# A change to a kernel

A Trainium2 kernel in raw Bass. Each change is traced through the code before it is run; then its result is given, and at the end why.

## The inputs

From the reference program:

~~~python
kernel_name = 'mk_gnn_resnorm_d4_gnn_r16_d47cf1'
~~~

The reference program's inputs, by name, type and shape:

~~~text
x: float32 [6250, 64]
src: int32 [106250]
dst: int32 [106250]
edge_type_16: int32 [106250]
edge_type_8: int32 [106250]
L0_gnn_weight: float32 [16, 64, 64]
L1_gnn_beta: float32 [1]
L2_gnn_W_l: float32 [64, 384]
L2_gnn_W_r: float32 [64, 384]
L2_gnn_att: float32 [6, 64]
L2_gnn_bias: float32 [64]
L3_gnn_W: float32 [2, 64, 64]
L3_gnn_coeff: float32 [8, 2]
L3_gnn_h_bias: float32 [64]
L3_gnn_loop_weight: float32 [64, 64]
~~~

## The kernel

This version passes the check below. Parts that the changes do not touch are left out, as marked.

~~~python
import math
from contextlib import ExitStack
import concourse.bass as bass
from concourse import mybir
P = 128
D = 64
N = 6250
NL = 49
NN = P * NL
E = 106250
NC = 832
EP = P * NC
CH = 16
NCH = NC // CH
# ... lines 15 to 17 left out
H = 6
HW = H * 65
RW = HW + H
# ... lines 21 to 23 left out
NG = NL // GN
# ... lines 25 to 29 left out
N0 = 8
RA = 4
LAM, ALP = 1.0507009873554805, 1.6732632423543772
HF = ((1999, 8), (1361, 9), (1733, 7), (1117, 10), (1871, 6), (1553, 9))
TWINS = [(a_, b_) for a_ in range(len(HF)) for b_ in range(a_)]
NPR = len(TWINS)
class Chain:
# ... lines 37 to 41 left out
    def hold(self):
        if self.n:
            self.e.wait_ge(self.sem, self.n)
    def then(self, make):
        self.hold()
        self.up(make())
def gathered_before(L, b):
# ... lines 49 to 55 stand in the diff
def pairs_of(l0, n):
    return [(l0 + i, min(2, n - i), i // 2) for i in range(0, n, 2)]
def build(nc, x, src, dst, et16, et8, w0, beta, wl, wr, att, bias2, w3, coeff, hbias, loopw, out):
# ... lines 59 to 63 left out
    AX = mybir.AxisListType.X
# ... lines 65 to 68 left out
    s0 = dram("s0", (EP + 1, D))
    s1 = dram("s1", (EP + 1, 66))
    s2 = dram("s2", (EP + 1, RW))
# ... lines 72 to 77 left out
    with ExitStack() as ctx:
        names = ["tu", "m3", "e8", "ata", "att", "ao", "ab", "ae", "am", "ap", "ar", "at", "ax", "bad", "bb", "edges", "f1", "f2", "fin", "fina", "flag", "fr",
                 "i0", "init", "kn", "lp", "ma", "mp", "mv", "n0", "n1", "n3", "na", "oe", "of", "ofo", "or", "orl", "ot",
# ... lines 81 to 89 left out
        S = {n: ctx.enter_context(nc.semaphore("k_" + n)) for n in names}
# ... lines 91 to 98 left out
        X = sb("X", [P, NL, D])
        R = sb("R", [P, NL, D])
        I0 = R[:].rearrange("p l d -> p (l d)")[:, 0:NC].bitcast(I32)
        W0 = R[:].rearrange("p l d -> p (l d)")[:, NC:NC + 2 * R0 * D]
        ident = sb("ident", [P, P])
# ... lines 104 to 111 left out
        CTn = sb("CTn", [P, P])
        En = sb("En", [P, P])
# ... lines 114 to 136 left out
        zrow = sb("zrow", [1, RW])
        zr1 = sb("zr1", [1, 66])
        ARENA = 38400
        AR = sb("AR", [P, ARENA])
# ... lines 141 to 151 left out
        PS = [ctx.enter_context(nc.psum_tensor(f"ps{i}", [P, 512], F32)) for i in range(8)]
        def load(e, o, i, sem):
            e.dma_start(o, i, allow_slow_non_contiguous=True).then_inc(S[sem], 16)
# ... lines 155 to 160 left out
        def chunk_view(st, c):
            return st[0:EP, :].rearrange("(p j) d -> p j d", j=NC)[:, c * CH:(c + 1) * CH, :].rearrange("p j d -> p (j d)")
        def columns_view(st, at, n):
            return st[0:EP, :].rearrange("(p j) d -> p j d", j=NC)[:, at:at + n, :].rearrange("p j d -> p (j d)")
# ... lines 165 to 250 left out
        def resort_g(e, k):
            g.iota(IO, [[1, NN]], base=0, channel_multiplier=0).then_inc(S[f"f{min(k, 1)}io"], 1)
# ... lines 253 to 267 left out
        def masks_v(e, c, k):
# ... lines 269 to 278 left out
            v.tensor_scalar(dg[:, 1, :], ident[:], df_, None, op0=ALU.mult).then_inc(S[f"rv{min(k, 1)}"], 1)
# ... lines 280 to 301 left out
        def hist_v(e, c, k, ch):
# ... lines 303 to 308 left out
            v.tensor_tensor(ohh, bc(dhi[:, ch * CH:(ch + 1) * CH].unsqueeze(2), [P, CH, 98]),
                            bc(hip.unsqueeze(1), [P, CH, 98]), ALU.is_equal).then_inc(S[f"hoh{min(k, 1)}"], 1)
            v.tensor_tensor(ohl, bc(dlo[:, ch * CH:(ch + 1) * CH].unsqueeze(2), [P, CH, 64]),
                            bc(lop.unsqueeze(1), [P, CH, 64]), ALU.is_equal).then_inc(S[f"hoh{min(k, 1)}"], 1)
# ... lines 313 to 323 left out
        def carries_v(e, c):
            c.hold()
            v.tensor_scalar(ramps, ident[:], pf, None, op0=ALU.mult).then_inc(S["tl"], 1)
# ... lines 327 to 336 left out
        def carried_v(e, tl, q, row):
            v.tensor_tensor(tl[:, q, :].rearrange("p (l d) -> p l d", l=GN),
                            bc(LOH[:, q * GN:(q + 1) * GN].unsqueeze(2), [P, GN, D]),
                            bc(row.unsqueeze(1), [P, GN, D]), ALU.mult).then_inc(S["tl"], 1)
# ... lines 341 to 403 left out
        def lin_at(c, j):
            return 16 * c + j
# ... lines 406 to 408 left out
        def linear_chunk_g(e, tab, idx, c):
            b = c % N0
            buf = ring0(c)
            if c >= N0:
                e.wait_ge(S[f"s_{b}"], 16 * (c // N0))
                e.wait_ge(S["lin0"], lin_at(c - N0 + 1, 0))
# ... lines 415 to 417 left out
        def linear_chunk_v(e, c):
# ... lines 419 to 421 left out
            else:
                e.wait_ge(S[f"g_{c % N0}"], 16 * CH * (c // N0 + 1) - (16 * CH // 2 if c == NCH - 1 else 0))
            for j in range(CH):
                if c == 0 and j == 0:
                    continue
                if c == NCH - 1 and j == CH // 2:
                    e.wait_ge(S["late"], 16 * CH // 2)
                if c or j > 1:
                    e.wait_ge(S["lin0"], lin_at(c, j) - 1)
# ... lines 431 to 433 left out
        def linear_chunk_y(e, st, c):
            n = CH // 2 if c == NCH - 1 else CH
            for j in range(0, CH, n):
                e.wait_ge(S["lin0"], lin_at(c, j + n - 1))
# ... lines 438 to 458 left out
        def raw_spread_v(e, c):
# ... lines 460 to 462 left out
            v.tensor_tensor(Z0[:, c % 2, :].rearrange("p (j a d) -> p j a d", j=CH, a=RA),
                            bc(ring0(c).unsqueeze(2), [P, CH, RA, D]),
                            bc(oa0[:, c * CH:(c + 1) * CH, :].unsqueeze(3), [P, CH, RA, D]), ALU.mult).then_inc(S["rz"], 1)
# ... lines 466 to 495 left out
        def raw_out(u, b):
            c, q = divmod(u, 4)
            for h in range(2):
                at = 4 * q + 2 * h
                yield (ring0(c)[:, at:at + 2, :], PS[YB[u % 2][h]][:].rearrange("p (j b d) -> p j b d", j=2, b=RA)[:, :, b, :],
                       bc(mb0[:, c * CH + at:c * CH + at + 2, b].unsqueeze(2), [P, 2, D]))
# ... lines 502 to 505 left out
        def raw_pick_v(e, u):
            e.wait_ge(S["ry"], u + 1)
            e.wait_ge(S["rb"], 2 * (u + 1))
            for b in range(1, RA):
                for h, (o, y, m_) in enumerate(raw_out(u, b)):
                    if b > 1:
# ... lines 512 to 520 stand in the diff
                gather(nb[:, i, :], st[:], endi[:, q * GN + i:q * GN + i + 1], f"nod_{q % 2}")
        def norm_v(e, c, y, o, stat, n=GN):
            sh = [P, n, D]
            mu, rs, sq = mus[:, 0:n], rss[:, 0:n], sqs[:, 0:n, :]
            c.then(lambda: v.reduce_sum(mu, y, AX))
            c.then(lambda: v.tensor_scalar(mu, mu, 1.0 / D, None, op0=ALU.mult))
            c.then(lambda: v.tensor_tensor(y, y, bc(mu.unsqueeze(2), sh), ALU.subtract))
            c.then(lambda: v.tensor_tensor(sq, y, y, ALU.mult))
            c.then(lambda: v.reduce_sum(rs, sq, AX))
# ... lines 530 to 532 left out
            c.then(lambda: v.tensor_tensor(o, y, bc(rs.unsqueeze(2), sh), ALU.mult))
# ... lines 534 to 536 left out
        xv = X[:].rearrange("p l d -> p (l d)")
        y0v = y0.rearrange("(p l r) d -> p (l r d)", l=NL, r=R0)
        RT0 = R0 * D
        def y0_turn_t(e, u):
# ... lines 541 to 543 left out
            for l, w, i in pairs_of(l0, n):
                m = t.transpose(PS[2 + u % 2][0:w * D, i * P:(i + 1) * P], xv[:, l * D:(l + w) * D], ident[:])
            m.then_inc(S["y0t"], 1)
        def y0_turn_v(e, u):
            l0, n = batches[u]
            rows, hi = (P, n // 2 * P) if n > 1 else (D, P)
# ... lines 550 to 553 left out
            v.tensor_copy(xtt[0:rows, u % 2, 0:hi], PS[2 + u % 2][0:rows, 0:hi]).then_inc(S["y0x"], 1)
# ... lines 555 to 562 left out
        def y0_products_t(e, u):
            e.wait_ge(S["y0x"], u + 1)
            for k, w, i, o, hf, y in y0_parts(u):
                rows, at = slice(0, w * D), hf * RT0
# ... lines 567 to 583 left out
        zz = R
        NG0 = arena(23400, 2, GN * D)
        TL0 = arena(24400, NG, GN * D)
        K0 = 18
        def carried0_t(e, q):
            if q == 0:
                e.wait_ge(S["rv0"], 5)
            e.wait_ge(S["tl"], 2 + q)
            t.matmul(PS[q][:, 0:GN * D], KH[:], TL0[:, q, :], start=True, stop=True).then_inc(S["pmd"], 1)
        def nodes0_v(e, q):
            nb = NG0[:, q % 2, :].rearrange("p (l d) -> p l d", l=GN)
# ... lines 595 to 610 left out
        def to_edges_g(q, rows, sem):
            for l in range(q * GN, (q + 1) * GN):
                scatter(xd, rows[:, l, :], stai[:, l:l + 1], sem)
# ... lines 614 to 651 left out
        def soft1(e, c, i):
# ... lines 653 to 682 left out
            else:
                if c >= 3:
                    e.wait_ge(S[f"s_{c % 3}"], stored_before(1, c % 3) + 16 * (c // 3))
# ... lines 686 to 694 left out
        def px1(e, c):
# ... lines 696 to 699 left out
            if c >= 3:
                e.wait_ge(S[f"s_{c % 3}"], stored_before(1, c % 3) + 16 * (c // 3))
            v.tensor_tensor(Sv[:, :, 0:D], Gv[:, :, 0:D], bc(pe_.unsqueeze(2), [P, CH, D]), ALU.mult).then_inc(S["p1"], 1)
            v.tensor_copy(Sv[:, :, D], pe_).then_inc(S["p1"], 1)
        def step1(e, c, j):
# ... lines 705 to 710 left out
            if c or j > 1:
                e.wait_ge(S["t1"], 16 * c + j - 1)
            v.scalar_tensor_tensor(out=Sv[:, j, 0:65], in0=Sv[:, j - 1, 0:65] if j else Sp[:, CH - 1, 0:65],
                                   scalar=gf[:, c * CH + j:c * CH + j + 1] if j else pf1[:, c % 2, CH:CH + 1],
                                   in1=Sv[:, j, 0:65], op0=ALU.mult, op1=ALU.add).then_inc(S["t1"], 1)
# ... lines 716 to 736 left out
        def layer1_g(e):
            e.wait_ge(S["xt"], 16 * NG)
# ... lines 739 to 741 left out
        def layer1_y(e):
            for c in range(3):
                x1_chunk(e, c)
            for c in range(NCH):
                if c + 3 < NCH:
                    x1_chunk(e, c + 3)
                e.wait_ge(S["t1"], 16 * c + 15)
                e.wait_ge(S["q1"], q1_at(c + 1))
                load(e, chunk_view(s1, c), S1[:, c % 3, :], f"s_{c % 3}")
        def mend_tiles(heads, base):
            aw = heads * 65
            o, tiles = base, []
            for shape in ((aw + heads,), (heads, P), (heads, P), (aw,), (heads,), (heads,), (heads,), (heads,), (heads,)):
                tiles.append(arena(o, *shape))
                n = 1
                for k in shape:
# ... lines 758 to 781 stand in the diff
                            ALU.mult).then_inc(S["mv"], 1)
            mr = fr[:, aw:aw + heads]
            e.wait_ge(S["rowg"], 16 * L)
            e.wait_ge(S["mv"], (L - 1) * 5 + heads + 2)
            c.then(lambda: v.tensor_tensor(Mx, mr, mc, ALU.max))
            c.hold()
            v.tensor_tensor(w1, mr, Mx, ALU.subtract).then_inc(S["mv"], 1)
            v.tensor_tensor(w2, mc, Mx, ALU.subtract).then_inc(S["mv"], 1)
            frv = fr[:, 0:aw].rearrange("p (h d) -> p h d", h=heads)
            tv = Ts.rearrange("p (h d) -> p h d", h=heads)
            e.wait_ge(S["ma"], 3 * L)
            c.up(v.tensor_tensor(frv, frv, bc(w1.unsqueeze(2), [P, heads, 65]), ALU.mult))
            e.wait_ge(S["mp"], 2 * L)
            c.up(v.tensor_tensor(tv, PS[2][:, 0:aw].rearrange("p (h d) -> p h d", h=heads),
                                 bc(w2.unsqueeze(2), [P, heads, 65]), ALU.mult))
            c.then(lambda: v.tensor_tensor(frv, frv, tv, ALU.add))
            c.hold()
            v.tensor_copy(mr, Mx).then_inc(S["fr"], 1)
        def mend_soft_t(e, L, heads, base):
            aw = heads * 65
            fr, dgm, mk, Ts = mend_tiles(heads, base)[0:4]
            e.wait_ge(S["mv"], (L - 1) * 5 + heads)
            for i in range((heads + 2) // 3):
                k_ = min(3, heads - 3 * i)
                m = t.matmul(PS[i][:, 0:k_ * P], ones[:], dgm[:, 3 * i:3 * i + k_, :].rearrange("p a b -> p (a b)"),
                             start=True, stop=True)
            m.then_inc(S["mp"], 1)
            e.wait_ge(S["mv"], (L - 1) * 5 + heads + 2)
            t.matmul(PS[2][:, 0:aw], Cq[:], Ts, start=True, stop=True).then_inc(S["mp"], 1)
        def mend_soft_a(e, L, heads, base):
            fr, dgm, mk, Ts, mseg, mc, Mx, w1, w2 = mend_tiles(heads, base)
            e.wait_ge(S["mv"], (L - 1) * 5 + heads + 1)
            s.activation(mseg, mseg, ACT.Exp).then_inc(S["ma"], 1)
            e.wait_ge(S["mv"], (L - 1) * 5 + heads + 4)
            s.activation(w1, w1, ACT.Exp).then_inc(S["ma"], 1)
            s.activation(w2, w2, ACT.Exp).then_inc(S["ma"], 1)
        def mend_soft_g(e, L, st, heads, base, nbuf):
            fr = mend_tiles(heads, base)[0]
            stored_all(e, L, nbuf)
            gather(fr, st[:], fixg[:], "rowg")
            e.wait_ge(S["fr"], L)
            scatter(st[:], fr, fixs[:], "rows")
        NG1 = arena(23400, 2, GN * 66)
# ... lines 825 to 830 left out
        K1 = 12
        T1 = S1[:, (NCH - 1) % 3, :].rearrange("p (j d) -> p j d", j=CH)[:, CH - 1, :]
        def nodes1_v(e, q):
            nb = NG1[:, q % 2, :].rearrange("p (l d) -> p l d", l=GN)
# ... lines 835 to 842 left out
        def own_t_t(e, q):
            e.wait_ge(S["n1"], K1 * (q + 1))
# ... lines 845 to 849 left out
        def own_t_a(e, q):
# ... lines 851 to 854 left out
            for rows, lo, hi in ((P, 0, 3 * P), (D, 3 * P, 4 * P)):
                s.copy(xq[0:rows, q % 2, lo:hi], PS[q % 2][0:rows, lo:hi]).then_inc(S["ox"], 1)
# ... lines 857 to 897 left out
        def own_r_v(e, u):
# ... lines 899 to 903 left out
            v.reduce_sum(es[:, cols, :], view, AX).then_inc(S["or"], 1)
        XS = arena(0, NX, CH * P)
        XB2 = arena(10240, 3, CH * D)
        S2 = arena(13312, 2, CH * RW)
# ... lines 908 to 913 left out
        Bf = Bb[:, 0:H * CH].rearrange("p (h j) -> p h j", h=H)
        pf2 = arena(37216, 2, H * (CH + 1))
        pw2 = PS[5][:, 0:H * (CH + 1)]
# ... lines 917 to 922 stand in the diff
        def s2v(c):
            return S2[:, c % 2, :].rearrange("p (j d) -> p j d", j=CH)
        def p2v(c):
# ... lines 926 to 1002 left out
        def pf_t(e, c):
            e.wait_ge(S["ae"], c + 1)
            if c:
                e.wait_ge(S["q2"], q2_at(c - 1) + (5 if c > 1 else 4))
            for i in range(4):
                m = t.transpose(PS[7][:, i * P:(i + 1) * P], ETs[:, i * P:(i + 1) * P], ident[:])
            m.then_inc(S["pf"], 1)
# ... lines 1010 to 1012 left out
        def chunk2_t(e, c):
            for q in range(NGR):
                u = c * NGR + q
# ... lines 1016 to 1029 stand in the diff
                if c:
                    pe_a(e, c - 1)
                return
            if i == 17:
                if c:
                    pf_a(e, c - 1)
                return
            u = c * NGR + q
            if k == 0:
# ... lines 1039 to 1045 stand in the diff
            if c == 0 and i in (1, 5):
                return
            n = q2_at(c) + (i - 1 if c == 0 and i else i)
            if n:
                e.wait_ge(S["q2"], n)
            if i == 0:
                e.wait_ge(S["ab"], c + 1)
                e.wait_ge(S["bb"], 1)
                if c:
                    e.wait_ge(S["am"], c)
                m = v.tensor_copy(Bf[:, :, 1:CH], bc(Bn[:, c * CH + 1:(c + 1) * CH].unsqueeze(1), [P, H, CH - 1]))
            elif i == 1:
                m = v.scalar_tensor_tensor(out=eb[:, :, 0], in0=Sp[:, CH - 1, HW:], scalar=Bn[:, c * CH:c * CH + 1],
                                           in1=eb[:, :, 0], op0=ALU.add, op1=ALU.max)
            elif i == 2:
                m = v.tensor_tensor_scan(mf2.rearrange("p h j -> p (h j)"), Bf.rearrange("p h j -> p (h j)"),
                                         eb.rearrange("p h j -> p (h j)"), -BIG, ALU.add, ALU.max)
            elif i == 3:
                m = v.tensor_tensor_scan(mb2.rearrange("p h j -> p (h j)")[:, ::-1], Bb[:, 1:][:, ::-1],
                                         mf2.rearrange("p h j -> p (h j)")[:, ::-1], -BIG, ALU.add, ALU.max)
            elif i == 4:
                m = v.tensor_tensor(p2v(c).rearrange("p h (q i) -> p h q i", q=4), logits,
                                    mb2.rearrange("p h (q i) -> p h q i", q=4), ALU.subtract)
# ... lines 1069 to 1072 left out
        def exp2_a(e, c):
# ... lines 1074 to 1079 left out
            if c >= 2:
                e.wait_ge(S[f"s_{c % 2}"], stored_before(2, c % 2) + 16 * (c // 2))
            if c >= 2:
                e.wait_ge(S["p2"], 5 * (c - 1))
            s.copy(s2v(c)[:, :, HW:].rearrange("p j h -> p h j"), mb2).then_inc(S["am"], 1)
        def px2(e, c):
# ... lines 1086 to 1088 left out
            if c:
                pq = pw2[:, H * CH:H * CH + H]
                e.wait_ge(S["t2"], 16 * c - 1)
                v.tensor_tensor(tmp2, s2v(c - 1)[:, CH - 1, 0:HW].rearrange("p (h d) -> p h d", h=H),
                                bc(pq.unsqueeze(2), [P, H, 65]), ALU.mult).then_inc(S["p2"], 1)
            if c >= 2:
                e.wait_ge(S[f"s_{c % 2}"], stored_before(2, c % 2) + 16 * (c // 2))
            for h in range(HV):
                v.tensor_tensor(Sv[:, :, h * 65:h * 65 + D], xsv(c)[:, :, 0:D],
                                bc(pe_[:, h, :].unsqueeze(2), [P, CH, D]), ALU.mult).then_inc(S["p2"], 1)
        def px2_a(e, c, i):
            Sv, pe_ = s2v(c), p2v(c)
            if i == 0:
                if c >= 2:
                    e.wait_ge(S[f"s_{c % 2}"], stored_before(2, c % 2) + 16 * (c // 2))
# ... lines 1104 to 1111 left out
        def step2(e, c, j):
# ... lines 1113 to 1118 left out
            if c or j > 1:
                e.wait_ge(S["t2"], 16 * c + j - 1)
# ... lines 1121 to 1126 left out
            m.then_inc(S["t2"], 1)
        def layer2_v(e):
            vc.hold()
# ... lines 1130 to 1136 left out
            for c in range(NCH):
                for j in range(CH):
                    if c + 4 < NCH:
                        fill2(e, c + 4, j)
# ... lines 1141 to 1146 stand in the diff
            for c in range(2):
                for i in A_ORDER:
                    chunk2_a(e, c, i)
            exp2_a(e, 0)
            at = 0
            for n, i in enumerate(A_ORDER):
# ... lines 1153 to 1156 left out
            for c in range(NCH - 1):
                if c == NCH - 3:
                    for ch in range(3):
                        pm_a(e, NCH * NGR - 1, ch)
                exp2_a(e, c + 1)
                at = 0
# ... lines 1163 to 1169 stand in the diff
                        at += 1
        def layer2_t(e):
            for c in range(NCH):
# ... lines 1173 to 1177 left out
            pf_t(e, NCH - 1)
        def layer2_g(e):
            e.wait_ge(S["xt"], 16 * NG + 16 * NG)
# ... lines 1181 to 1183 left out
        def layer2_y(e):
            for c in range(3):
                x2_chunk(e, c)
            for c in range(3, 5):
                x2_chunk(e, c)
# ... lines 1189 to 1197 stand in the diff
        wv = arena(31100, 6, GN * H)
        O2 = arena(31400, 2, GN * D)
        O3 = arena(32300, GN, D)
# ... lines 1201 to 1204 left out
        def heads(x):
# ... lines 1206 to 1208 left out
        def head2_v(e, q):
            nb = sums2(q)
            sl = slice(q * GN, (q + 1) * GN)
            mm, w1, w3_ = heads(wv[:, 4, :]), heads(wv[:, q % 2, :]), heads(wv[:, 2 + q % 2, :])
            c = wvc
            e.wait_ge(S[f"nod_{q % 2}"], 2 * 16 * GN * len(range(q % 2, NG, 2)) + 16 * GN * (q // 2 + 1))
            c.then(lambda: v.tensor_tensor(mm, nb[:, :, HW:], es[:, sl, :], ALU.max))
            c.then(lambda: v.tensor_tensor(w1, nb[:, :, HW:], mm, ALU.subtract))
            c.up(v.tensor_tensor(w3_, es[:, sl, :], mm, ALU.subtract))
        def weighted_v(e, q):
            w1, w3_, dd = heads(wv[:, q % 2, :]), heads(wv[:, 2 + q % 2, :]), heads(wv[:, 5, :])
# ... lines 1220 to 1243 left out
        def head2_a(e, q):
            w1, w3_ = wv[:, q % 2, :], wv[:, 2 + q % 2, :]
            e.wait_ge(S["wv"], KW * q + 3)
            s.activation(w1, w1, ACT.Exp).then_inc(S["wva"], 1)
# ... lines 1248 to 1302 left out
        def norm2_v(e, q):
# ... lines 1304 to 1310 left out
            v.tensor_tensor(X[:, sl, :], o2, bc(rs.unsqueeze(2), [P, GN, D]), ALU.mult).then_inc(S["kn"], 1)
# ... lines 1312 to 1333 left out
        def basis_chunk_g(e, c):
# ... lines 1335 to 1338 left out
            for j in range(CH):
                gather(buf[:, j, :], xt3, Si[:, c * CH + j:c * CH + j + 1],
                       "late" if c == NCH - 1 and j >= CH // 2 else f"g_{b}")
        def basis_chunk_v(e, c):
# ... lines 1343 to 1345 left out
            m3c.then(lambda: v.tensor_tensor(OH3, bc(E8[:, c * CH:(c + 1) * CH].unsqueeze(2), [P, CH, R3]),
                                             bc(rel.unsqueeze(1), [P, CH, R3]), ALU.is_equal))
            m3c.then(lambda: v.tensor_tensor(PR3.rearrange("p b (j r) -> p b j r", r=R3),
                                             bc(OH3.unsqueeze(1), [P, NBS, CH, R3]),
                                             bc(cov.unsqueeze(2), [P, NBS, CH, R3]), ALU.mult))
            m3c.then(lambda: v.reduce_sum(CW3, PR3.rearrange("p b (j r) -> p b j r", r=R3), AX))
            n = CH // 2 if c == NCH - 1 else CH
            e.wait_ge(S[f"g_{b}"], gathered_before(3, b) + 16 * CH * (c // NBUF + 1) - 16 * (CH - n))
            if c >= 3:
                e.wait_ge(S[f"s_{c % 3}"], stored_before(3, c % 3) + 16 * (c // 3))
            for k in range(0, CH, n):
                if k:
                    e.wait_ge(S["late"], 16 * CH)
                m3c.then(lambda: v.tensor_tensor(cur[:, k:k + n, :].rearrange("p j (b d) -> p j b d", b=NBS),
                                                 bc(buf[:, k:k + n, :].unsqueeze(2), [P, n, NBS, D]),
                                                 bc(CW3[:, :, k:k + n].rearrange("p b j -> p j b").unsqueeze(3), [P, n, NBS, D]),
                                                 ALU.mult))
                e.wait_ge(S["m3"], 4 * (c + 1) + (k > 0))
                for j in range(k, k + n):
# ... lines 1365 to 1371 stand in the diff
        def basis_chunk_y(e, c):
            n = CH // 2 if c == NCH - 1 else CH
            for j in range(0, CH, n):
                e.wait_ge(S["lin3"], lin_at(c, j + n - 1))
                load(e, columns_view(s3, c * CH + j, n), s3v(c)[:, j:j + n, :].rearrange("p j d -> p (j d)"), f"s_{c % 3}")
        def turn3_t(e, q):
            if q:
                e.wait_ge(S["xta"], 2 * q)
            for l, w, i in pairs_of(q * GN, GN):
                m = t.transpose(PS[3][0:w * D, i * P:(i + 1) * P], xv[:, l * D:(l + w) * D], ident[:])
            m.then_inc(S["xtt"], 1)
        def turn3_a(e, q):
# ... lines 1384 to 1386 left out
            for rows, lo, hi in ((P, 0, 3 * P), (D, 3 * P, 4 * P)):
                s.copy(xtl[0:rows, q % 2, lo:hi], PS[3][0:rows, lo:hi]).then_inc(S["xta"], 1)
# ... lines 1389 to 1397 left out
        def loop3_v(e, q):
            sl = slice(q * GN, (q + 1) * GN)
            e.wait_ge(S["lp"], q + 1)
            for hf, n in ((0, 4), (1, 3)):
                ps = PS[(4, 7)[hf]][:, 0:n * D].rearrange("p (l d) -> p l d", d=D)
                cols = slice(q * GN + hf, q * GN + hf + 2 * n - 1, 2)
                v.tensor_tensor(R[:, cols, :], X[:, cols, :], ps, ALU.add).then_inc(S["rl"], 1)
# ... lines 1405 to 1421 left out
        def last3_t(e):
            e.wait_ge(S["lin3"], NC - 1)
            t.transpose(PS[2][:, 0:P], Tl3, ident[:]).then_inc(S["pmd"], 1)
# ... lines 1425 to 1456 left out
        def nodes3_v(e, q):
            l0, n = G3[q]
            nb = H3[:, q % 2, 0:n * D].rearrange("p (l d) -> p l d", l=n)
# ... lines 1460 to 1468 left out
        def _(e):
# ... lines 1470 to 1510 left out
            for q in range(NG):
                sl = slice(q * GN, (q + 1) * GN)
                e.wait_ge(S["n0"], K0 * q + 16)
                load(e, rows_view(xt1, sl), xts[:, sl, :].rearrange("p l d -> p (l d)"), "xt")
            e.wait_ge(S["to"], 16 * NL)
            e.wait_ge(S["xt"], 16 * NG)
            e.wait_ge(S["flag"], 2)
            oneway = e.value_load(flag[0:1, 1:2])
# ... lines 1519 to 1525 left out
            for q in range(NG):
                sl = slice(q * GN, (q + 1) * GN)
                e.wait_ge(S["n1"], K1 * (q + 1))
                load(e, rows_view(xt2, sl), X[:, sl, :].rearrange("p l d -> p (l d)"), "xt")
            e.wait_ge(S["to"], 16 * NL + 16 * NL)
            e.wait_ge(S["xt"], 16 * NG + 16 * NG)
            e.wait_ge(S["or"], 2 * NG)
            oneway2 = e.value_load(flag[0:1, 1:2])
            with e.If(oneway2 != 0):
                exchange_y(e, 2)
            layer2_y(e)
            for q in range(NG):
                sl = slice(q * GN, (q + 1) * GN)
                e.wait_ge(S["kn"], q + 1)
                load(e, rows_view(xt3, sl), X[:, sl, :].rearrange("p l d -> p (l d)"), "xt")
            for c in range(NCH):
                basis_chunk_y(e, c)
            for q, (l0, n) in enumerate(G3):
                sl = slice(l0, l0 + n)
# ... lines 1545 to 1550 stand in the diff
            g.affine_select(out=ident[:], in_=ones[:], compare_op=ALU.is_equal, fill=0.0, base=0, pattern=[[-1, P]],
                            channel_multiplier=1).then_inc(S["pl"], 1)
            g.affine_select(out=lower[:], in_=ones[:], compare_op=ALU.is_gt, fill=0.0, base=0, pattern=[[1, P]],
                            channel_multiplier=-1).then_inc(S["pl"], 1)
            g.iota(hi98, [[1, 98]], base=0, channel_multiplier=0).then_inc(S["pl"], 1)
            g.iota(pidx, [[0, 1]], base=0, channel_multiplier=1).then_inc(S["pl"], 1)
            g.iota(lo64, [[1, 64]], base=0, channel_multiplier=0).then_inc(S["pl"], 1)
# ... lines 1558 to 1561 left out
            with e.If(unsorted != 0):
# ... lines 1563 to 1569 left out
            for c in range(1, FR):
                raw_chunk_g(e, c, f"g_{c}")
            for i in range(4):
# ... lines 1573 to 1621 stand in the diff
            for q in range(NG - 2):
                e.wait_ge(S["wv"], KW * (q + 1))
                node_gathers(2, q + 2, N2, s2)
            e.wait_ge(S["xt"], T0)
            for c in range(NCH):
                basis_chunk_g(e, c)
            stored_all(e, 3, 3)
# ... lines 1629 to 1633 left out
        def _(e):
            load(e, X[:], x.rearrange("(p l) d -> p l d", l=NL), "w0in")
# ... lines 1636 to 1645 left out
            for q in range(NG):
                e.wait_ge(S["n0"], K0 * q + 8)
                s.sqrt(rs, rs).then_inc(S["na"], 1)
                e.wait_ge(S["n0"], K0 * q + 13)
# ... lines 1650 to 1652 left out
            mend_soft_a(e, 1, 1, 14000)
            for q in range(NG):
                e.wait_ge(S["n1"], K1 * q + 10)
# ... lines 1656 to 1663 left out
            own_z_a(e, 2 * NG - 1)
            own_e_a(e, 2 * NG - 2)
            own_e_a(e, 2 * NG - 1)
# ... lines 1667 to 1673 stand in the diff
                    finish_a(e, q - 2)
                if q < NG:
                    weighted_a(e, q)
# ... lines 1677 to 1691 left out
        vc = Chain(None, S["v"])
        n0c, n1c, n3c = Chain(None, S["n0"]), Chain(None, S["n1"]), Chain(None, S["n3"])
        rc, xc = Chain(None, S["f0v"]), Chain(None, S["f1v"])
        wvc, fc, tuc, m3c = Chain(None, S["wv"]), Chain(None, S["fin"]), Chain(None, S["tu"]), Chain(None, S["m3"])
        def twin_v(e, i):
            if i < 4 * len(HF):
                tile_, of = (HS, Si) if i < 2 * len(HF) else (HD, Dd)
                k, second = divmod(i % (2 * len(HF)), 2)
                m_, k_ = HF[k]
# ... lines 1701 to 1714 left out
        def _(e):
# ... lines 1716 to 1721 left out
            v.memset(zrow[:], 0.0).then_inc(S["init"], 1)
            e.wait_ge(S["init"], 5)
            v.memset(zrow[0:1, HW:], -BIG).then_inc(S["init"], 1)
# ... lines 1725 to 1734 left out
            v.tensor_reduce(bad, scr, AX, ALU.max).then_inc(S["bad"], 1)
# ... lines 1736 to 1784 left out
            for c in range(FR, NCH):
# ... lines 1786 to 1789 left out
                if c == FR + 28:
                    vc.hold()
                    v.tensor_tensor(acc[:, 0:NPR], acc[:, 0:NPR], acc[:, 16:16 + NPR], ALU.subtract).then_inc(S["bad"], 1)
# ... lines 1793 to 1795 left out
                    vc.then(lambda: v.tensor_reduce(sm[:, 13:14], acc[:, 0:NPR], AX, ALU.max))
                    vc.then(lambda: v.tensor_scalar(sm[:, 13:14], sm[:, 13:14], 0.5, None, op0=ALU.is_gt))
                    vc.hold()
# ... lines 1799 to 1802 left out
            vc.hold()
# ... lines 1804 to 1808 left out
            n0c.hold()
            e.wait_ge(S["to"], 16 * NL)
            e.wait_ge(S["xt"], 16 * NG)
            e.wait_ge(S["flag"], 2)
            oneway = e.value_load(flag[0:1, 1:2])
# ... lines 1814 to 1819 stand in the diff
                v.memset(VP[(1 - hf) * D:(2 - hf) * D, hf, :], 0.0).then_inc(S["wpz"], 1)
                v.memset(xq[D:P, hf, 3 * P:4 * P], 0.0).then_inc(S["wpz"], 1)
            for q in range(NG):
# ... lines 1823 to 1828 left out
            n1c.hold()
            e.wait_ge(S["to"], 16 * NL + 16 * NL)
            e.wait_ge(S["xt"], 16 * NG + 16 * NG)
            e.wait_ge(S["or"], 2 * NG)
            oneway2 = e.value_load(flag[0:1, 1:2])
# ... lines 1834 to 1840 stand in the diff
                if q >= 2:
                    bias2_v(e, q - 2)
                if q < NG:
# ... lines 1844 to 1852 left out
            vc.hold()
# ... lines 1854 to 1861 left out
            vc.hold()
# ... lines 1863 to 1868 left out
        def _(e):
# ... lines 1870 to 1897 left out
            e.wait_ge(S["n0"], K0 * NG)
            e.wait_ge(S["to"], 16 * NL)
            e.wait_ge(S["xt"], 16 * NG)
            e.wait_ge(S["flag"], 2)
            oneway = e.value_load(flag[0:1, 1:2])
            with e.If(oneway != 0):
                exchange_t(e, 1)
            mend_soft_t(e, 1, 1, 14000)
# ... lines 1906 to 1916 left out
            e.wait_ge(S["to"], 16 * NL + 16 * NL)
            e.wait_ge(S["xt"], 16 * NG + 16 * NG)
            e.wait_ge(S["or"], 2 * NG)
            oneway2 = e.value_load(flag[0:1, 1:2])
# ... lines 1921 to 1927 stand in the diff
            e.wait_ge(S["kn"], NG)
            for q in range(NG):
                turn3_t(e, q)
# ... lines 1931 to 1936 left out
def kernel(**inputs):
# ... lines 1938 to 1942 left out
    for name in _INS:
# ... lines 1944 to 1946 left out
        elif name == "dst":
            a = np.concatenate([a, np.full((EP + NC - E,), N, a.dtype)])
        elif name == "src":
            a = np.concatenate([a, np.full((EP - E,), N, a.dtype)])
        elif name in ("edge_type_16", "edge_type_8"):
# ... lines 1952 to 1958 left out
~~~

## The check

Each version is built for the chip and then run in the instruction-level simulator with its race detector on. The run must end, and the outputs must be finite and agree with the reference within bounds. A version can fail by a data race, a semaphore race, a deadlock, NaN or inf, wrong values, a read of memory that it has not written, or a refusal by the build. The simulator fills memory that was never written with NaN and refuses most reads of bytes that still belong to an earlier tile.

## Change 1, to the kernel above

~~~diff
--- before.py
+++ after.py
@@ -49,7 +49,7 @@
     late = 16 * CH // 2 if L and b == (NCH - 1) % N0 else 0
     return sum(16 * CH // h * len(range(b // h, NCH, n)) for n, h in ((N0, 1), (4, 1), (NX, 2), (4, 1))[0:L] if b // h < n) - late
 def stored_before(L, b):
-    late = 16 if L and b == (NCH - 1) % N0 else 0
+    late = (16 if L and b == (NCH - 1) % N0 else 0) + (48 if L > 2 and b == (NCH - 1) % 2 else 0)
     return sum(16 * len(range(b, NCH, n)) for n in (N0, 3, 2, 3)[0:L] if b < n) + late
 def bc(a, shape):
     return a.broadcast_to(shape)
@@ -512,9 +512,9 @@
                         e.wait_ge(S["rc"], 6 * u + 2 * (b - 2) + h + 1)
                     v.copy_predicated(o, m_, y).then_inc(S["rc"], 1)
         def stored_all(e, L, n):
-            halves = 16 if L in (0, 3) else 0
+            more = (16, 0, 48, 16)[L]
             for b in range(n):
-                e.wait_ge(S[f"s_{b}"], stored_before(L, b) + 16 * len(range(b, NCH, n)) + (halves if b == (NCH - 1) % n else 0))
+                e.wait_ge(S[f"s_{b}"], stored_before(L, b) + 16 * len(range(b, NCH, n)) + (more if b == (NCH - 1) % n else 0))
         def node_gathers(L, q, NBt, st):
             nb = NBt[:, q % 2, :].rearrange("p (l d) -> p l d", l=GN)
             for i in range(GN):
@@ -758,24 +758,31 @@
                     n *= k
                 o += n
             return tiles
-        def mend_soft_v(e, c, L, Tl, heads, base):
+        def mend_max_v(e, c, L, Tl, heads, base, i):
             aw = heads * 65
             fr, dgm, mk, Ts, mseg, mc, Mx, w1, w2 = mend_tiles(heads, base)
             ml = Tl[:, aw:aw + heads]
             nb = (heads + 2) // 3
+            if i < heads:
+                v.tensor_scalar(dgm[:, i, :], ident[:], ml[:, i:i + 1], None, op0=ALU.mult).then_inc(S["mv"], 1)
+                return
+            if i == heads:
+                e.wait_ge(S["mv"], (L - 1) * 5 + heads)
+                e.wait_ge(S["mp"], 2 * L - 1)
+            i, (msk, res) = (i - heads, (En, mseg)) if i <= heads + nb else (i - heads - nb - 1, (CTn, mc))
+            if i < nb:
+                k_ = min(3, heads - 3 * i)
+                c.then(lambda: v.tensor_tensor(mk[:, 3 * i:3 * i + k_, :], PS[i][:, 0:k_ * P].rearrange("p (a b) -> p a b", b=P),
+                                               bc(msk[:].unsqueeze(1), [P, k_, P]), ALU.add))
+            elif i == nb:
+                c.then(lambda: v.tensor_reduce(res, mk, AX, ALU.max))
+            else:
+                c.hold()
+                v.tensor_tensor(mseg, ml, mseg, ALU.subtract).then_inc(S["mv"], 1)
+        def mend_soft_v(e, c, L, Tl, heads, base):
+            aw = heads * 65
+            fr, dgm, mk, Ts, mseg, mc, Mx, w1, w2 = mend_tiles(heads, base)
             e.wait_ge(S[f"t{L}"], NC - 1)
-            for h in range(heads):
-                v.tensor_scalar(dgm[:, h, :], ident[:], ml[:, h:h + 1], None, op0=ALU.mult).then_inc(S["mv"], 1)
-            e.wait_ge(S["mv"], (L - 1) * 5 + heads)
-            e.wait_ge(S["mp"], 2 * L - 1)
-            for msk, res in ((En, mseg), (CTn, mc)):
-                for i in range(nb):
-                    k_ = min(3, heads - 3 * i)
-                    c.then(lambda: v.tensor_tensor(mk[:, 3 * i:3 * i + k_, :], PS[i][:, 0:k_ * P].rearrange("p (a b) -> p a b", b=P),
-                                                   bc(msk[:].unsqueeze(1), [P, k_, P]), ALU.add))
-                c.then(lambda: v.tensor_reduce(res, mk, AX, ALU.max))
-            c.hold()
-            v.tensor_tensor(mseg, ml, mseg, ALU.subtract).then_inc(S["mv"], 1)
             e.wait_ge(S["ma"], 3 * L - 2)
             Tv = Tl[:, 0:aw].rearrange("p (h d) -> p h d", h=heads)
             v.tensor_tensor(Ts.rearrange("p (h d) -> p h d", h=heads), Tv, bc(mseg.unsqueeze(2), [P, heads, 65]),
@@ -917,6 +924,7 @@
         tmp2 = PS[5][:, 112:112 + HW].rearrange("p (h d) -> p h d", h=H)
         ETs = arena(37810, 512)
         logits = PS[7][:].rearrange("p (i q x) -> p x q i", i=4, q=4)[:, 0:H]
+        B2 = 2 * CH * P
         T2 = S2[:, (NCH - 1) % 2, :].rearrange("p (j d) -> p j d", j=CH)[:, CH - 1, :]
         def xsv(c):
             return XS[:, c % NX, :].rearrange("p (j d) -> p j d", j=CH)
@@ -1016,14 +1024,13 @@
                 pt_t(e, u)
                 if u == 0:
                     continue
-                if c and q == 2:
-                    pf_t(e, c - 1)
                 for ch in range(3):
                     pm_t(e, u - 1, ch)
                     if c and q == 1:
                         pe_t(e, c - 1, ch)
                 if c and q == 1:
                     pe_t(e, c - 1, 3)
+                    pf_t(e, c - 1)
         def chunk2_a(e, c, i):
             q, k = divmod(i, 4)
             if i == 16:
@@ -1039,7 +1046,7 @@
                 pt_a(e, u)
             elif u:
                 pm_a(e, u - 1, k - 1)
-        A_ORDER = (0, 1, 2, 3, 4, 5, 6, 7, 16, 8, 17, 9, 10, 11, 12, 13, 14, 15)
+        A_ORDER = (0, 1, 2, 3, 4, 5, 6, 7, 16, 17, 8, 9, 10, 11, 12, 13, 14, 15)
         def soft2(e, c, i):
             Sp = s2v(c - 1)
             pq = pf2[:, c % 2, H * CH:H * CH + H]
@@ -1141,6 +1148,10 @@
                     step2(e, c, j)
                     if c + 1 < NCH and j >= CH - 8 and j - (CH - 8) < 6:
                         soft2(e, c + 1, j - (CH - 8))
+                    if c == NCH - 1 and j < 13:
+                        if j == 0:
+                            e.wait_ge(S["am"], NCH)
+                        mend_max_v(e, vc, 2, T2, H, B2, j)
                 if c + 1 < NCH:
                     px2(e, c + 1)
         def layer2_a(e):
@@ -1163,7 +1174,7 @@
                 for n, i in enumerate(A_ORDER):
                     if c + 3 < NCH:
                         chunk2_a(e, c + 3, i)
-                    elif c == NCH - 3 and n in (7, 10):
+                    elif c == NCH - 3 and n in (7, 9):
                         (pe_a if n == 7 else pf_a)(e, NCH - 1)
                     while at * 18 < (n + 1) * 33:
                         px2_a(e, c + 1, at)
@@ -1189,9 +1200,11 @@
             for c in range(NCH):
                 if c + 5 < NCH:
                     x2_chunk(e, c + 5)
-                e.wait_ge(S["t2"], 16 * c + 15)
                 e.wait_ge(S["am"], c + 1)
-                load(e, chunk_view(s2, c), S2[:, c % 2, :], f"s_{c % 2}")
+                n = CH // 4 if c == NCH - 1 else CH
+                for j in range(0, CH, n):
+                    e.wait_ge(S["t2"], 16 * c + j + n - 1)
+                    load(e, columns_view(s2, c * CH + j, n), S2[:, c % 2, j * RW:(j + n) * RW], f"s_{c % 2}")
         N2 = arena(13312, 2, GN * RW)
         U = arena(20200, 2, GN * H * D)
         TU = arena(28400, GN, H * D)
@@ -1365,7 +1378,7 @@
                     if c == 0 and j == 0:
                         continue
                     if c or j > 1:
-                        v.drain()
+                        e.wait_ge(S["lin3"], lin_at(c, j) - 1)
                     v.scalar_tensor_tensor(out=cur[:, j, :], in0=cur[:, j - 1, :] if j else prv[:, CH - 1, :],
                                            scalar=gf[:, c * CH + j:c * CH + j + 1], in1=cur[:, j, :],
                                            op0=ALU.mult, op1=ALU.add).then_inc(S["lin3"], 1)
@@ -1545,6 +1558,36 @@
                 e.wait_ge(S["n3"], K3 * (q + 1))
                 load(e, rows_view(out, sl), X[:, sl, :].rearrange("p l d -> p (l d)"), "outd")
             e.wait_ge(S["outd"], 16 * len(G3))
+        def first_nodes_g(e):
+            e.wait_ge(S["zrow"], 64)
+            e.wait_ge(S["rv0"], 5)
+            e.wait_ge(S["zf"], 16 * NCH)
+            stored_all(e, 0, N0)
+            node_gathers(0, 0, NG0, s0)
+            for q in range(NG):
+                if q + 1 < NG:
+                    if q >= 1:
+                        e.wait_ge(S["n0"], K0 * (q - 1) + 10)
+                    node_gathers(0, q + 1, NG0, s0)
+                if q:
+                    e.wait_ge(S["n0"], K0 * q)
+                    to_edges_g(q - 1, zz, "to")
+            e.wait_ge(S["n0"], K0 * NG)
+            to_edges_g(NG - 1, zz, "to")
+        def second_nodes_g(e):
+            mend_soft_g(e, 1, s1, 1, 14000, 3)
+            e.wait_ge(S["rows"], 16)
+            node_gathers(1, 0, NG1, s1)
+            for q in range(NG):
+                if q + 1 < NG:
+                    if q >= 1:
+                        e.wait_ge(S["n1"], K1 * q)
+                    node_gathers(1, q + 1, NG1, s1)
+                if q:
+                    e.wait_ge(S["n1"], K1 * q)
+                    to_edges_g(q - 1, X, "to")
+            e.wait_ge(S["n1"], K1 * NG)
+            to_edges_g(NG - 1, X, "to")
         @block.gpsimd
         def _(e):
             e.wait_ge(S["init"], 1)
@@ -1573,49 +1616,27 @@
                 e.wait_ge(S[f"ys{i}"], 16 * len(range(i, (NL + 1) // 2, 4)))
             for c in range(FR, NCH):
                 linear_chunk_g(e, y0, I0, c)
-            e.wait_ge(S["zrow"], 64)
-            e.wait_ge(S["rv0"], 5)
-            e.wait_ge(S["zf"], 16 * NCH)
-            stored_all(e, 0, N0)
-            node_gathers(0, 0, NG0, s0)
-            for q in range(NG):
-                if q + 1 < NG:
-                    if q >= 1:
-                        e.wait_ge(S["n0"], K0 * (q - 1) + 10)
-                    node_gathers(0, q + 1, NG0, s0)
-                if q:
-                    e.wait_ge(S["n0"], K0 * q)
-                    to_edges_g(q - 1, zz, "to")
-            e.wait_ge(S["n0"], K0 * NG)
-            to_edges_g(NG - 1, zz, "to")
-            e.wait_ge(S["xt"], 16 * NG)
-            e.wait_ge(S["to"], 16 * NL)
             e.wait_ge(S["flag"], 2)
             oneway = e.value_load(flag[0:1, 1:2])
             with e.If(oneway != 0):
+                first_nodes_g(e)
+                e.wait_ge(S["xt"], 16 * NG)
+                e.wait_ge(S["to"], 16 * NL)
                 exchange_g(e, 1, zz)
+            with e.If(oneway == 0):
+                first_nodes_g(e)
             layer1_g(e)
-            mend_soft_g(e, 1, s1, 1, 14000, 3)
-            e.wait_ge(S["rows"], 16)
-            node_gathers(1, 0, NG1, s1)
-            for q in range(NG):
-                if q + 1 < NG:
-                    if q >= 1:
-                        e.wait_ge(S["n1"], K1 * q)
-                    node_gathers(1, q + 1, NG1, s1)
-                if q:
-                    e.wait_ge(S["n1"], K1 * q)
-                    to_edges_g(q - 1, X, "to")
-            e.wait_ge(S["n1"], K1 * NG)
-            to_edges_g(NG - 1, X, "to")
-            e.wait_ge(S["xt"], 16 * NG + 16 * NG)
-            e.wait_ge(S["to"], 16 * NL + 16 * NL)
-            e.wait_ge(S["or"], 2 * NG)
             oneway2 = e.value_load(flag[0:1, 1:2])
             with e.If(oneway2 != 0):
+                second_nodes_g(e)
+                e.wait_ge(S["xt"], 16 * NG + 16 * NG)
+                e.wait_ge(S["to"], 16 * NL + 16 * NL)
+                e.wait_ge(S["or"], 2 * NG)
                 exchange_g(e, 2, X)
+            with e.If(oneway2 == 0):
+                second_nodes_g(e)
             layer2_g(e)
-            mend_soft_g(e, 2, s2, H, 0, 2)
+            mend_soft_g(e, 2, s2, H, B2, 2)
             e.wait_ge(S["rows"], 32)
             node_gathers(2, 0, N2, s2)
             node_gathers(2, 1, N2, s2)
@@ -1667,7 +1688,7 @@
             e.wait_ge(S["to"], 16 * NL + 16 * NL)
             e.wait_ge(S["or"], 2 * NG)
             layer2_a(e)
-            mend_soft_a(e, 2, H, 0)
+            mend_soft_a(e, 2, H, B2)
             head2_a(e, 0)
             for q in range(NG + 2):
                 if q >= 2:
@@ -1814,6 +1835,9 @@
             with e.If(oneway != 0):
                 exchange_v(e, 1)
             layer1_v(e)
+            e.wait_ge(S["t1"], NC - 1)
+            for i in range(6):
+                mend_max_v(e, vc, 1, T1, 1, 14000, i)
             mend_soft_v(e, vc, 1, T1, 1, 14000)
             for hf in range(2):
                 v.memset(WP[(1 - hf) * D:(2 - hf) * D, hf, :], 0.0).then_inc(S["wpz"], 1)
@@ -1834,7 +1858,7 @@
             with e.If(oneway2 != 0):
                 exchange_v(e, 2)
             layer2_v(e)
-            mend_soft_v(e, vc, 2, T2, H, 0)
+            mend_soft_v(e, vc, 2, T2, H, B2)
             e.wait_ge(S["fr"], 2)
             head2_v(e, 0)
             for q in range(NG + 2):
@@ -1921,7 +1945,7 @@
             with e.If(oneway2 != 0):
                 exchange_t(e, 2)
             layer2_t(e)
-            mend_soft_t(e, 2, H, 0)
+            mend_soft_t(e, 2, H, B2)
             projected_t(e, 0)
             for q in range(1, NG):
                 projected_t(e, q)
~~~

### Trace

1. Hunks in order.
 - `stored_before`: +48 for L > 2 on b = (NCH-1)%2 = 51%2 = 1.
 - `stored_all`: extra is (16, 0, 48, 16)[L].
 - `mend_soft_v` is split: `mend_max_v(..., i)` takes the diagonals, both max passes and the subtract (`mv`, `mp`, chain `vc`, PS[0] and PS[1]).
 - `B2 = 4096` becomes the arena base of the layer 2 mend tiles on all engines.
 - `pf_t` moves to the end of q == 1; in `A_ORDER`, 17 moves before 8; the tail index goes 10 to 9.
 - `layer2_v`: thirteen mend pieces run inside chunk 51.
 - `layer2_y`: the last store is split in four, on `s_1`.
 - `basis_chunk_v`: `v.drain()` becomes a `lin3` wait.
 - gpsimd: node phases sit inside `If` branches, and the `xt`/`to`/`or` waits remain only when the flag is non-zero.
 - vector: `t1` wait and six pieces for layer 1.

2. Store counts. Chunk 51 uses n = 4, j = 0, 4, 8, 12, so four increments of 16 land on `s_1` where one did: +48. `stored_all(2)` adds 48 at b = 1. Layer 3's `stored_before(3, 1)` adds 48, and b = 0 and 2 add none. `stored_before(2, ·)` is untouched, since L > 2 is false. The counts agree.

3. Can an earlier wait on `s_1` be met by the new increments? Waits for chunk 51 ask for 16*25, the stores of chunks 1 to 49. V's wait is in `px2(51)`, before t2 of chunk 51. ACT's first is in `exp2_a(51)`, before am = 52, which SP awaits. The `px2_a` i == 0 wait asks for the same value, and ACT has already waited for it in `exp2_a`. The value was already reached, and no ambiguous intermediate value is awaited.

4. Do the quarter stores read finished rows? Step (c, j) leaves t2 = 16c+j because (0,0) is skipped. The store at j waits 16c+j+n-1: 819, 823, 827, 831 for chunk 51. For c = 0 it is 15, as before. The m columns are covered by `am` >= c+1. Later steps write only their own row and read row j-1. Source `S2[:, 1, j*RW:(j+4)*RW]` and `columns_view` both have 4*RW per partition.

5. `mend_max_v` indices. With heads = 6, nb = 2: i = 0..5 diagonals; 6, 7 En adds; 8 reduce; 9, 10 CTn adds (i-9 = 0, 1); 11 reduce; 12 subtract. That is `j < 13`. With heads = 1, nb = 1: 0; 1, 2; 3, 4; 5, hence `range(6)`. `mv` for L = 2: 5+6 = 11, mseg 12, Ts 13, w1/w2 15, matching the PE and ACT waits. Each mk rewrite follows the reduce through `c.then`, and the final subtract holds.

6. Is `ml` written when read at c = 51, j = 0? It is row 15, columns HW: of chunk 51, written by the ACT copy that increments `am`. `e.wait_ge(S["am"], NCH)` stands before the first piece. Step output is read only in `mend_soft_v` after `t2` >= NC-1. Layer 1 gets `t1` >= NC-1 before its pieces.

7. New arena base. Tiles take 396+768+768+390+30 = 2352 words: 4096..6447. XS slots are 2048 words; XB2 at 10240 with the layout implies NX = 5. Slots 2 and 3 last held chunks 47 and 48; chunks 50 and 51 are in slots 0 and 1. ACT's `px2_a` of 47 and 48 precedes am = 52, V's reads are covered by the `p2` wait that ACT passes before am = 52, and PE's transposes were consumed by ACT copies earlier than am = 52. The old base 0 would have overlapped slots 0 and 1, of which slot 1 was still live. The gather into `fr` follows `stored_all(2)`, and those stores were issued after `am` = 52. Closed, with NX inferred.

8. Does the early matmul into PS[0] and PS[1] collide? PE waits `mv` = 11, and V produced those after am = 52. On ACT the last `pm_a`, `pe_a`, `pf_a` run at c == NCH-3, before `exp2_a(51)`. What can still run is `px2_a(51)` and step2 on V. `pw2` and `tmp2` are PS[5] and logits PS[7]; the body of `p2v` is left out, but `pq` beside it is in `pf2`, an arena tile. No printed line puts a bank 0 or 1 access there. PS[2] is written only after mv = 13, after t2 = 831.

9. Deadlock in chunk 51? V at j = 0 waits for `exp2_a(51)`, which needs soft2(51) (done during chunk 50), `p2` >= 254 and the store of chunk 49; none needs a later V step. At j = 6 V waits `mp` = 3; PE has ended `layer2_t` and needs mv = 11, already issued. No cycle.

10. `pf_t` move. PE in chunk c: pt, pm and pe of q = 1, then `pf_t(c-1)` waits `ae` >= c. ACT: 4..7, 16 (`pe_a`, gives ae), 17 (`pf_a`), then 8. Both sides move the same way. The q2 wait asks for soft2(c-2) i = 4. ACT reaches chunk2_a(c'+3) after `exp2_a(c'+1)`, so V's soft2(c'+1) does not depend on this ACT work. For c = 2 it is soft2(0), before `exp2_a(0)`. In the tail, 17 has index 9, as `(7, 9)` says.

11. `lin3` wait: lin_at(c, j)-1 = 16c+j-1 is exactly the previous step's count; (0,1) reads row 0, covered by the `m3` wait. At (51, 8) the wait on `m3` 4*52+1 covers the second half product. A semaphore wait is the fence the Trainium skill asks for between a Vector write and the next Vector read.

12. Removed gpsimd waits, flag zero. Removed: `xt`, `to`, then `xt`, `to`, `or`. `layer1_g` begins with `xt` >= 16*NG and `layer2_g` with `xt` for both, so the gathered tables are stored. `to` guards xd, loaded by SP, which keeps its wait. Second-phase scatters to xd follow `n1`, which depends on V, itself past `to` = 16*NL and past SP's loads of xd. PE's wait for `to` = 16*NL precedes `n1` as well, through mp.

13. `or` would protect buffers of the own-node work against layer 2 gathers only if the two overlapped. The gathers fill XS, 0..10239. The own-tile addresses (lines 825 to 830 and 857 to 897) are left out; the neighbour NG1 is at 23400 and ends at 24323, which suggests the tiles lie above the XS ring. This is the open risk.

14. Flag load moved up: `flag` >= 2 is still awaited before the first load. Its producer is left out; V's twin comparison runs in the layer 0 chunk loop, ahead of the `n0` work. If the producer depended on node gathers, it would hang; the printed `bad` lines in that loop point the other way. The second load reads the same word, which no printed line rewrites.

15. Weighing. No certain fault appears. The riskiest new access is the early layer 2 gather into XS without `or`; for the mend tiles at 4096, `e.wait_ge(S["am"], NCH)` closes the reuse. The forecast is that the version passes, with the hidden own-tile addresses as the main doubt.

Verdict before the run: it passes the check (chance of passing: 77 in 100).

### Result

The version passed the check. It also gave the right result on a Trainium2 chip.

## Why change 1 passed

A near version failed with a data race:

~~~text
RaceCondition: Single-core race (core 0)
READ(AR) without proper synchronization with prior op WRITE(AR) which is DVE instruction #6174, but this READ is only synchronized with DVE instructions through #6173.
Prior Instruction I-55556 : DVE TensorScalarPtr wait:S[k_m3]>=4 out=[dt.float32@AR_set+128:[[38400, 128], [1, 128]]] in=[dt.float32@AR_set:[[38400, 128], [1, 128]], dt.float32@gf_set+1:[[832, 128], [1, 1]], dt.float32@AR_set+128:[[38400, 128], [1, 128]]] op0=AluOpType.mult reverse0=False op1=AluOpType.add reverse1=False apply_transpose=False is_tensor_scalar_addr=False is_scalar_tensor_tensor=True is_tensor_tensor_scan=False negate_second_output=False  update:S[k_lin3]++1
[cut]
~~~

From that version to this one (the hunks that bear on the fault; 16 others are left out):

~~~diff
--- before.py
+++ after.py
@@ -1366,5 +1379,5 @@
                         continue
                     if c or j > 1:
-                        pass
+                        e.wait_ge(S["lin3"], lin_at(c, j) - 1)
                     v.scalar_tensor_tensor(out=cur[:, j, :], in0=cur[:, j - 1, :] if j else prv[:, CH - 1, :],
                                            scalar=gf[:, c * CH + j:c * CH + j + 1], in1=cur[:, j, :],
~~~

The change takes `v.drain()` out of the loop in `basis_chunk_v`, where each step reads the row that the Vector step just before it wrote. The line that keeps this right is `e.wait_ge(S["lin3"], lin_at(c, j) - 1)`. With `lin_at` = 16c + j and step (0, 0) skipped, it asks for every earlier increment. Step (0, 2) waits for 1, which only step (0, 1) gives.

The near version had `pass` in that place. Its message names write #6174 with `wait:S[k_m3]>=4`, output `AR_set+128`, scalar `gf_set+1` and `k_lin3`++: step (0, 1) writing row 1. The unsynchronised reader is cut from the message; it is likely step (0, 2), whose `in0` is row 1 and whose knowledge stops at #6173. Step (0, 1) itself was safe, because the `m3` wait covers row 0.

The rule is in the message, and the Trainium skill's VectorE page agrees: the pipeline flush after an op does not make a same-engine read-after-write safe, while a semaphore does. In the kernel before the change `v.drain()` protected the same lines.

The other moved accesses passed with their printed waits, such as `e.wait_ge(S["am"], NCH)` ahead of the early mend pieces. No run of a version without those waits is shown.

The trace in hindsight. Step 11 decided it: it matched 16c+j-1 to the previous step's count and treated the wait as the needed fence, exactly the place where the near version broke. 

Step 7 inferred `NX`; step 8 relied on left-out bodies for banks 0 and 1. Step 13 rested on left-out own-tile addresses and step 14 on the unseen producer of `flag`. For the simulator, the pass settles that none of these gives a race or hang on the tested input. A run with the flag set the other way is not shown. The right result on the chip is one observed run.

To carry over. When a drain between dependent Vector steps is replaced, check that the new wait's value reaches the immediately preceding writer at the first unskipped step and at chunk edges, and that whatever covers the exempted step really covers the row it reads.
